# A change to a kernel

A Trainium2 kernel in raw Bass. Each change is traced through the code before it is run; then its result is given, and at the end why.

## The inputs

From the reference program:

~~~python
kernel_name = 'mk_gnn_resnorm_d2_gnn_r8_3ee653'
~~~

The reference program's inputs, by name, type and shape:

~~~text
x: float32 [6250, 64]
src: int32 [200000]
dst: int32 [200000]
edge_type_32: int32 [200000]
edge_weight: float32 [200000]
L0_gnn_weight: float32 [4, 64, 64]
L0_gnn_w_comp: float32 [32, 4]
L0_gnn_bias: float32 [64]
L1_gnn_W: float32 [64, 64]
L1_gnn_b: float32 [64]
~~~

## The kernel

This version passes the check below. Parts that the changes do not touch are left out, as marked.

~~~python
import concourse.bass as bass
from concourse import mybir
from contextlib import ExitStack
N = 6250
E = 200000
D = 64
R = 32
B = 4
P = 128
CH = 8
U = 3
WIN = 44
CHUNKS = -(-E // P)
ITERS = CHUNKS // (CH * U)
TAIL = CHUNKS - ITERS * CH * U
GROUPS = ITERS * U + 1
BLOCKS = -(-CHUNKS // P)
LEFT = CHUNKS - (BLOCKS - 1) * P
TURN = 4
TURNS = -(-BLOCKS // TURN)
STEPS = (ITERS + 1) * U
TILES = -(-N // P)
WB = 107
NPAD = TILES * P + max(WIN, WB)
BATCH_TILES = (7, 7, 7, 7, 7, 6, 4, 4)
BATCHES = len(BATCH_TILES)
BATCH = max(BATCH_TILES)
FIRST_TILE = [sum(BATCH_TILES[:b]) for b in range(BATCHES + 1)]
HALF = B // 2
EXTRA = -(-N // WIN)
DENSE = U * CH
QUAD = 4
QUADS = CH // QUAD
QUARTERS = U * QUADS
DENSE_CHUNKS = ITERS * DENSE
SPREAD = 7
LANE = P // QUAD
LEAST = 91
BLK = TILES * WB
KEYS = TILES * SPREAD
REACH = SPREAD - 1
OWN = SPREAD - 2
OVER = 4
DENSE_OF = [range(s * CH, s * CH + CH) for s in range(U)]
PAIRS = DENSE // 2
NODES_OF = [OWN] * (DENSE - 1) + [SPREAD]
LAST_BANK = (DENSE - 1) % 4
ROUND = 12582912.0
TURNED_AT = (11, 20, 29, 39, 48, 56, 61)
FIRST_APPLIED = TURNED_AT[0]
FIRST_REGULAR = 5
FIRST_STEPS = FIRST_REGULAR * U
TWO_HOTS = (5, 8, 12)
FIRST_KEYS_AT = (2, 4, 10)
LATER_KEYS_AT = (12, 21, 30, 40, 49)
KEY_PIECES = [(0, 1), (1, 4), (5, 10)] + [(15 + 10 * m, 10) for m in range(5)]
MOST_KEYS = 10
CHECKED_AT = TURNED_AT[-1]
OPEN = (8, 18, 27, 36, 46, 54, 59)
QUOTA = {1: (1, 1, 1), 2: (1, 1, 1), 3: (2, 1, 2), 4: (3, 2, 2), 5: (3, 3, 3), 6: (3, 3, 3)}
AHEAD_FROM = 5
SLOT = BATCH * P
EARLY_SLOTS = (TILES - BATCH_TILES[-1]) * P // SLOT
FREED_BY = [min(b for b in range(BATCHES) if FIRST_TILE[b + 1] * P >= (v + 1) * SLOT) for v in range(EARLY_SLOTS)]
BANKS = 4
FETCHES = 4
MIXED_UNTIL = FIRST_REGULAR
FETCH_UNTIL = TURNED_AT[1] + 2
FETCHED = [i for i in range(FETCHES, FETCH_UNTIL) if i % FETCHES == FETCHES - 1]
FETCHED_ROWS = (24, 40, 32, 32)
# ... lines 71 to 76 stand in the diff
def tiles_done(b):
    return FIRST_TILE[batches_done(b)]
def first_hots():
    found, unit = {}, 0
    for step in range(2, FIRST_STEPS):
        found[step] = list(range(unit, unit + (2 if step in TWO_HOTS else 1)))
        unit = found[step][-1] + 1
    assert unit == FIRST_STEPS + 1
    return found
def apart(blocks):
    return [blocks[n] for m in range(0, len(blocks), 4) for n in (m + 1, m + 3, m, m + 2) if n < len(blocks)]
LATE = (4, 6, 14, 16, 18, 28)
NORMS_OF_Y = ((0, 1), (2, 3), (4, 5), (6,), (7,))
def plan_visits():
    steps, waiting = {}, []
    for i in range(ITERS):
        last = max([e for e in QUOTA if TURNED_AT[e] + 2 <= i], default=0)
        if last and i == TURNED_AT[last] + 2:
            seen = 0 if last == 1 else OPEN[last - 1]
            of_entered = [(b, k, k + 1, k == batches_done(b) > 0) for b in apart(range(seen, OPEN[last])) for k in range(batches_done(b), last + 1)]
            of_seen = [(b, last, last + 1, False) for b in apart(range(seen))]
            waiting = of_entered + waiting + of_seen if last >= AHEAD_FROM else waiting + of_seen + of_entered
        for s in range(U):
            n = QUOTA[last][s] if last else 0
            steps[i * U + s], waiting = waiting[:n], waiting[n:]
    late, joined = waiting[:LATE[-1]], [b for b, _, _, _ in waiting[LATE[-1]:]]
    assert all(unit[1:] == (BATCHES - 2, BATCHES - 1, False) for unit in waiting)
    rest = []
    for b in apart(range(TURNED_AT[-1])) + apart(range(TURNED_AT[-1], ITERS)):
        first = batches_done(b) if b >= OPEN[-1] else BATCHES - 1
        if b in joined:
            rest.append((b, BATCHES - 2, BATCHES, False))
        else:
            rest += [(b, k, k + 1, b >= OPEN[-1] and k == first) for k in range(first, BATCHES)]
    return steps, late, rest
VISITS, LEFT_OVER, REST = plan_visits()
UNITS = [unit for step in range(ITERS * U) for unit in VISITS[step]] + LEFT_OVER + REST
BEGUN = [sum(len(VISITS[m]) for m in range(n)) for n in range(ITERS * U + 1)]
REST_AT = len(UNITS) - len(REST)
LATE_AT = BEGUN[-1]
UNIT_WORDS = [(FIRST_TILE[end] - FIRST_TILE[k] + bool(with_partial)) * WB for _, k, end, with_partial in UNITS]
LATE_SLOT = max(UNIT_WORDS[LATE_AT:])
SLOTS = 27
COMPLETES = [max(n for n, (b, _, _, _) in enumerate(REST) if b < at) for at in TURNED_AT]
OVER_AT = 26
TAIL_AT = 40
KEPT_AT = {0: (40, 48), 10: (48, 56), 20: (56, 65)}
TRANSFORM_AFTER = [max(n + 1, OVER_AT + 5 * b + 2) for b, n in enumerate(COMPLETES)]
TAKE_AFTER = [n + 1 for n in TRANSFORM_AFTER]
BEGIN_AFTER = [min(n + 1, len(REST) - 1) for n in TAKE_AFTER]
NORM_AFTER = [min(n + 2, len(REST) - 1) for n in TAKE_AFTER]
EPS = 1e-5
# ... lines 129 to 134 stand in the diff
LAST = N - (TILES - 1) * P
def gnn_two_layers(nc, x, src, dst, etype, eweight, w0, w_comp, bias0, w1, bias1, out):
    f32 = mybir.dt.float32
    i32 = mybir.dt.int32
    bf16 = mybir.dt.bfloat16
    u8 = mybir.dt.uint8
    f16 = mybir.dt.float16
    ALU = mybir.AluOpType
    ACT = mybir.ActivationFunctionType
    AX = mybir.AxisListType
    table = nc.dram_tensor("x1_table", (TILES * P, D), f32, kind="Internal").ap()
    block_table = nc.dram_tensor("block_table", (ITERS * P, BLK), f32, kind="Internal").ap()
    partial_table = nc.dram_tensor("partial_table", (ITERS * P, WB), f32, kind="Internal").ap()
    edge_arrays = (src, dst, etype, eweight)
    SRC, DST, TYPE, WEIGHT = range(4)
    COLUMN = {SRC: 0, DST: 1, WEIGHT: 2}
    ctx = ExitStack()
    with ctx:
        def sb(name, shape, dt=f32):
            return ctx.enter_context(nc.sbuf_tensor(name, shape, dt))
        def pb(name, shape):
            return ctx.enter_context(nc.psum_tensor(name, shape, f32))
        def sem(name):
            return ctx.enter_context(nc.semaphore(name))
        ident = sb("ident", [P, P])
        ones = sb("ones", [P, P])
        lo = sb("lo", [P, 2])
        hi = sb("hi", [P, 2])
        span = sb("span", [P, 2])
        first_base = sb("first_base", [P, GROUPS])
        base_int = sb("base_int", [1, GROUPS], i32)
        max_span = sb("max_span", [P, 1])
        n_further = sb("n_further", [P, 1])
        no_node = sb("no_node", [P, P], bf16)
        over_of = sb("over_of", [P, 2])
        over_top = sb("over_top", [P, 8])
        over_ok = sb("over_ok", [P, OVER])
        over_chunk = sb("over_chunk", [1, OVER], i32)
        over_node = sb("over_node", [1, OVER], i32)
        over_idx = sb("over_idx", [P, OVER], i32)
        over_weights = sb("over_weights", [P, OVER])
        n_passes = sb("n_passes", [1, 1], i32)
        next_first = sb("next_first", [P, 2, 4], i32)
        worst = sb("worst", [P, 2])
        edges = sb("edges", [P, 3, CHUNKS])
        sources, dests, weights = (edges[:, COLUMN[a], :] for a in (SRC, DST, WEIGHT))
        idx = sb("idx", [P, U, CH], i32)
        gathered_rows = sb("gathered_rows", [P, U, CH, D + 4])
        y_room = gathered_rows[:, 1, :, :].rearrange("p c f -> p (c f)")[:, 0:BATCH * D].rearrange("p (t f) -> p t f", f=D)
        type_rows = sb("type_rows", [P, 2, QUARTERS, P], i32)
        type_hot = sb("type_hot", [P, U, 2, P], bf16)
        chunk_hits = sb("chunk_hits", [P, CH, SPREAD])
        chunk_factors = sb("chunk_factors", [P, 2, CH, LANE])
        window_row = sb("window_row", [P, B, WIN])
        window_keys = sb("window_keys", [P, QUADS, GROUPS])
        places = sb("places", [P, 2, QUADS, B, WIN])
        parts = sb("parts", [P, 2, QUADS, D])
        node_of_row = sb("node_of_row", [P, 1])
        basis_of_row = sb("basis_of_row", [P, 1])
        row_number = sb("row_number", [P, 1])
        tail_local = sb("tail_local", [P, TAIL])
        tail_starts = sb("tail_starts", [P, TAIL])
        offsets_room = sb("offsets_room", [65, ITERS * DENSE], i32)
        offsets = offsets_room[0:1, :].rearrange("p (i j) -> p i j", j=DENSE)
        listed_rows = offsets_room[32:32 + len(FETCHED), 0:P]
        fetched_rows = sb("fetched_rows", [P, D])
        LO_WORDS, NODE_WORDS, KEY_WORDS = 3 * PAIRS * P, PAIRS * KEYS, DENSE_CHUNKS // 2
        first_room = sb("first_room", [P, LO_WORDS + NODE_WORDS + 6 * KEY_WORDS])
        lo_room = first_room[:, 0:LO_WORDS]
        node_room = first_room[:, LO_WORDS:LO_WORDS + NODE_WORDS]
        key_words_at = [LO_WORDS + NODE_WORDS + q * KEY_WORDS for q in range(4)]
        hi_key, lo_key, node_key = (first_room[:, at:at + KEY_WORDS].bitcast(f16).rearrange("p (i j) -> p i j", j=DENSE)
                                    for at in key_words_at[0:3])
        starts = sb("starts", [P, ITERS, DENSE], mybir.dt.int16)
# ... lines 209 to 234 left out
        assert setup_at[0] <= LO_WORDS + NODE_WORDS
# ... lines 236 to 240 left out
        assert hits_at + CH * WIN <= LO_WORDS + NODE_WORDS and KEY_WORDS * 3 >= CHUNKS + GROUPS
# ... lines 242 to 274 left out
        assert (SLOTS - EARLY_SLOTS - n_room_slots) * LATE_SLOT <= LO_WORDS + NODE_WORDS + 6 * KEY_WORDS
# ... lines 276 to 280 left out
        for u, (b, k, end, with_partial) in enumerate(UNITS):
# ... lines 282 to 284 left out
                v = u % sum(freed_by <= opened for freed_by in FREED_BY)
            else:
                v = (EARLY_SLOTS + u - BEGUN[-1]) % SLOTS
            assert UNIT_WORDS[u] <= (SLOT if v < EARLY_SLOTS else LATE_SLOT)
            slot_of.append(v)
            used_last.append(free_at.get(v))
            free_at[v] = u
            loads_of[v] += 32 if with_partial else 16
            loads_until.append(loads_of[v])
        step_of_unit = [step for step in range(ITERS * U) for _ in VISITS[step]]
        loads_at, loads_begun = {step: [] for step in range(ITERS * U)}, 0
        for u in range(BEGUN[-1]):
            freed = (TURNED_AT[FREED_BY[slot_of[u]]] + 1) * U + 1 if used_last[u] is None else step_of_unit[used_last[u]]
            loads_begun = max(loads_begun, freed + 1, step_of_unit[u] - 2, UNITS[u][0] * U + 3 * U)
            assert loads_begun <= step_of_unit[u]
            loads_at[loads_begun].append(u)
        TOGETHER = BATCH * max(len(of) for of in NORMS_OF_Y)
        stats = sb("stats", [P, TOGETHER, 6])
        mean = sb("mean", [P, TOGETHER])
        half_diff = sb("half_diff", [P, TOGETHER])
        var_eps = sb("var_eps", [P, TOGETHER])
        std = sb("std", [P, TOGETHER])
        rstd = sb("rstd", [P, TOGETHER])
        neg_mean_rstd = sb("neg_mean_rstd", [P, TOGETHER])
        inv_deg = sb("inv_deg", [P, TILES])
        deg_scratch = sb("deg_scratch", [P, TILES])
        types_ps = pb("types_ps", [P, 512])
        coefs_ps = pb("coefs_ps", [P, 512])
        turn_ps = [types_ps, coefs_ps]
        partial_ps = coefs_ps[:, 64:64 + WB]
        dve_ps = pb("dve_ps", [P, 512])
        type_of_row = dve_ps[:, 0:1]
        win_iota = dve_ps[:, R:R + WIN]
        key_words = dve_ps[:, R + WIN:R + WIN + KEYS]
        key_iota = key_words.bitcast(f16).rearrange("p (v t) -> p v t", t=2)
        coef_w = dve_ps[:, 420:420 + CH * B].rearrange("p (c b) -> p c b", b=B)
        w_now_words = dve_ps[:, 460:460 + 3 * DENSE // 2].bitcast(i32)
        w_now = dve_ps[:, 460:460 + 3 * DENSE // 2].bitcast(bf16).rearrange("p (w j) -> p w j", w=3)
        key_now = dve_ps[:, 496:496 + QUADS]
        chunk_iota = dve_ps[:, R:R + SPREAD]
        sums_ps = [pb(f"sums_ps{s}", [P, 512]) for s in range(U)]
        node_ps = pb("node_ps", [P, 512])
        visit_ps = [coefs_ps[:, at:at + WB] for at in (176, 284, 392)]
        dense_ps = [pb("dense_ps", [P, 512]), node_ps, types_ps, sums_ps[2]]
        window_ps, parts_ps = sums_ps[0], sums_ps[1]
        over_ps = sums_ps[2]
        over_sums = coefs_ps[0:D, 0:OVER]
        tail_sums = partial_ps[0:D, 0:WIN]
        y_ps = [window_ps, parts_ps]
        x_loaded = sem("x_loaded")
        params_loaded = sem("params_loaded")
        dst_loaded = sem("dst_loaded")
        consts_ready = sem("consts_ready")
        pool_step = sem("pool_step")
        params_zeroed = sem("params_zeroed")
        diag_ready = sem("diag_ready")
        bases_spread = sem("bases_spread")
        passes_ready = sem("passes_ready")
        start_step = sem("start_step")
        bases_read = sem("bases_read")
        base_ready = sem("base_ready")
        base_again = sem("base_again")
        rows_loaded = {a: sem(f"rows_loaded{a}") for a in (SRC, DST, WEIGHT)}
        rows_are_float = {a: sem(f"rows_are_float{a}") for a in (SRC, DST)}
        types_loaded = [sem(f"types_loaded{r}") for r in range(2)]
        type_step = sem("type_step")
        wc_step = sem("wc_step")
        wc_ready = sem("wc_ready")
        sources_ready = sem("sources_ready")
        first_rows_loaded = sem("first_rows_loaded")
        weights_ready = sem("weights_ready")
        acc_zeroed = sem("acc_zeroed")
        rows_turned = sem("rows_turned")
# ... lines 358 to 363 stand in the diff
        rows_listed = sem("rows_listed")
        bytes_listed = sem("bytes_listed")
        rows_fetched = [sem(f"rows_fetched{r}") for r in range(2)]
        types_hot = sem("types_hot")
        coefs_ready = sem("coefs_ready")
        hits_ready = sem("hits_ready")
        coefs_weighted = sem("coefs_weighted")
        factors_ready = sem("factors_ready")
        group_summed = sem("group_summed")
        window_added = sem("window_added")
        nodes_out = sem("nodes_out")
        nodes_read = sem("nodes_read")
        h_step = sem("h_step")
        y_preset = sem("y_preset")
        deg_step = sem("deg_step")
        stats_ready = sem("stats_ready")
        norm_step = sem("norm_step")
        var_ready = sem("var_ready")
        std_ready = sem("std_ready")
        norm_ready = sem("norm_ready")
        bias_ready = sem("bias_ready")
        x1_normed = sem("x1_normed")
        y_normed = sem("y_normed")
        normed = [x1_normed, y_normed]
        x1_step = sem("x1_step")
        early_step = sem("early_step")
        early_ready = sem("early_ready")
        x1_turned = sem("x1_turned")
        self_added = sem("self_added")
        upper_cleared = sem("upper_cleared")
        ones_row_set = sem("ones_row_set")
        x1_stored = sem("x1_stored")
        nexts_loaded = sem("nexts_loaded")
        test_step = sem("test_step")
        firsts_ready = sem("firsts_ready")
        row_counted = sem("row_counted")
        rows_known = sem("rows_known")
        keys_spread = sem("keys_spread")
        window_keys_ready = sem("window_keys_ready")
        chunks_local = sem("chunks_local")
        rows_read = sem("rows_read")
        part_copied = sem("part_copied")
        key_taken = sem("key_taken")
        place_ready = sem("place_ready")
        starts_spread = sem("starts_spread")
        windows_known = sem("windows_known")
        starts_copied = sem("starts_copied")
        starts_ready = sem("starts_ready")
        offsets_ready = sem("offsets_ready")
        room_zeroed = sem("room_zeroed")
        room_free = sem("room_free")
        key_step = sem("key_step")
        lo_hots_ready = sem("lo_hots_ready")
        hots_ready = sem("hots_ready")
        key_iota_ready = sem("key_iota_ready")
        weights_taken = sem("weights_taken")
        dense_summed = sem("dense_summed")
        chunk_copied = sem("chunk_copied")
        tail_zeroed = sem("tail_zeroed")
        blocks_stored = [sem(f"blocks_stored{r}") for r in range(2)]
        block_applied = sem("block_applied")
        partial_taken = sem("partial_taken")
        partials_stored = [sem(f"partials_stored{r}") for r in range(2)]
        tail_gathered = sem("tail_gathered")
        tail_weighed = sem("tail_weighed")
        unit_loaded = [sem(f"unit_loaded{v}") for v in range(len(slots))]
        unit_read = sem("unit_read")
        unit_added = sem("unit_added")
        tail_summed = sem("tail_summed")
        tail_added = sem("tail_added")
        over_step = sem("over_step")
        overs_known = sem("overs_known")
        overs_spread = sem("overs_spread")
# ... lines 437 to 445 left out
        WHOLE = 16 * CH
        PER_PASS = [ITERS * WHOLE + (16 * TAIL if s == 0 else 0) for s in range(U)]
        FREE = 2 * U + 1
        FREE_BANKS = 3
        FREE_HOTS = DENSE
# ... lines 451 to 453 left out
        ALL_HOTS = DENSE_CHUNKS + FREE_HOTS
# ... lines 455 to 485 left out
        def load_rows(queue, a):
            to = edge_rows[:, COLUMN[a], :, :] if a == WEIGHT else edge_rows[:, COLUMN[a], :, :].bitcast(i32)
            rows = edge_arrays[a].rearrange("(c e) -> c e", e=P)
            whole = (BLOCKS - 1) * P
            cuts = (0, TURN, BLOCKS - 1) if a == SRC else (0, BLOCKS - 1)
            for t0, t1 in zip(cuts, cuts[1:]):
                loaded = first_rows_loaded if (a, t0) == (SRC, 0) else rows_loaded[a]
                queue.dma_start(to[:, t0:t1, :], rows[t0 * P:t1 * P, :].rearrange("(t p) e -> p t e", p=P)).then_inc(loaded, 16)
            queue.wait_ge(room_zeroed, 1)
            for p0, p1 in even(LEFT):
                queue.dma_start(to[p0:p1, BLOCKS - 1, :], rows[whole + p0:whole + p1, :]).then_inc(rows_loaded[a], 16)
        def load_unit(queue, u):
            b, k, end, with_partial = UNITS[u]
            v = slot_of[u]
            if used_last[u] is not None:
# ... lines 501 to 507 left out
            else:
                queue.wait_ge(dense_summed, ALL_HOTS)
# ... lines 510 to 516 left out
        def _(sp):
# ... lines 518 to 541 left out
            for r in range(2):
                sp.sem_inc(blocks_stored[r], 16)
                sp.sem_inc(partials_stored[r], 16 * FIRST_PARTIAL[r])
            passes = load_passes(sp)
            early = load_early(sp)
            def list_rows():
                of_fetched = src[0:(FETCHED[-1] + 1) * DENSE * P].rearrange("(m e) -> m e", e=FETCHES * DENSE * P)[1:, (FETCHES * DENSE - 1) * P:]
                sp.dma_start(listed_rows, of_fetched).then_inc(rows_listed, 16)
            def fetch_rows(i):
                m, v = divmod(i, FETCHES)
                if m < 1 or m > len(FETCHED):
                    return
                n = m - 1
                if v == 0 and n:
                    sp.wait_ge(rows_read, FETCHED[n - 1] * U + U + FREE)
                first = sum(FETCHED_ROWS[:v])
                for r in range(first, first + FETCHED_ROWS[v], REGISTERS):
                    end = min(r + REGISTERS, first + FETCHED_ROWS[v])
                    _, found = nc.values_load_multi_w_load_instructions(
                        listed_rows[n:n + 1, r:end], engines=[mybir.EngineType.SP], min_val=0, max_val=(N - 1) * D * 4,
                        skip_runtime_bounds_check_because="sources are rows of x, as the reference takes them")
# ... lines 563 to 567 left out
            def load_types(k, i, r):
                sp.wait_ge(types_hot, (k * (ITERS + 1) + i) * U + 1)
                for c in range(4):
                    rows = whole_types[bass.ds(i, 1), :, c, :].rearrange("i q e -> (i q) e").unsqueeze(0).to_broadcast([R, QUARTERS, P])
                    sp.dma_start(type_rows[R * c:R * c + R, r, :, :], rows).then_inc(types_loaded[r], 16)
            def load_last_types(k, r):
                sp.wait_ge(types_hot, (k * (ITERS + 1) + ITERS) * U + 1)
                for c in range(TAIL):
                    sp.dma_start(type_rows[R * c:R * c + R, r, 0, :], last_types[c:c + 1, :].to_broadcast([R, P])).then_inc(types_loaded[r], 16)
                sp.sem_inc(types_loaded[r], TYPE_LOADS - 16 * TAIL)
            def store_block(b, h):
                done = tiles_done(h)
                sp.wait_ge(chunk_copied, b * DENSE + DENSE + FREE_BANKS)
                sp.dma_start(block_table[bass.ds(b * P, P), done * WB:BLK],
                             blocks_out[:, h % 2, done:TILES, :].rearrange("p h w -> p (h w)")).then_inc(blocks_stored[h % 2], 16)
            def store_partial(b, h):
                sp.wait_ge(partial_taken, b + 1)
                sp.dma_start(partial_table[bass.ds(b * P, P), :], partials[:, h % 2, :]).then_inc(partials_stored[h % 2], 16)
            with sp.If(early == 1):
                list_rows()
                for i in range(2):
                    load_types(0, i, i)
                sp.wait_ge(bytes_listed, 1)
                for i in range(FIRST_REGULAR):
                    load_types(0, i + 2, i % 2)
                    fetch_rows(i)
                    store_block(i, i)
                for i in range(FIRST_REGULAR, ITERS):
                    if i < ITERS - 2:
                        load_types(0, i + 2, i % 2)
                    elif i == ITERS - 2:
                        load_last_types(0, i % 2)
                    fetch_rows(i)
                    if tiles_done(i - 1):
                        store_partial(i - 1, i - 1)
                    if i == ITERS - 1:
                        for u in range(LATE_AT, LATE_AT + n_room_slots):
                            load_unit(sp, u)
                    store_block(i, i)
                for u in range(LATE_AT + n_room_slots, LATE_AT + SLOTS):
                    load_unit(sp, u)
                store_partial(ITERS - 1, ITERS - 1)
                for u in range(LATE_AT + SLOTS, len(UNITS)):
                    load_unit(sp, u)
            with sp.If(early == 0):
                with sp.Fori(0, passes) as k:
                    for i in range(2):
                        load_types(k, i, i)
                    with sp.Fori(0, ITERS // 2 - 1) as m:
                        for r in range(2):
                            load_types(k, m * 2 + (r + 2), r)
                    load_types(k, ITERS - 1, 0)
                    load_last_types(k, 1)
                sp.sem_inc(room_free, 1)
            sp.wait_ge(y_normed, BATCHES)
            sp.dma_start(out[FIRST_TILE[-2] * P:(TILES - 1) * P, :].rearrange("(t p) f -> p t f", p=P),
                         h_nodes[:, FIRST_TILE[-2]:TILES - 1, :]).then_inc(y_stored, 16)
            for p0, p1 in even(LAST):
                sp.dma_start(out[(TILES - 1) * P + p0:(TILES - 1) * P + p1, :], h_nodes[p0:p1, TILES - 1, :]).then_inc(y_stored, 16)
            sp.wait_ge(y_stored, 16 * (BATCHES + 2))
        @block.gpsimd
        def _(pool):
            nc.gpsimd.memset(ones[:, 0:P], 1.0).then_inc(pool_step, 1)
            nc.gpsimd.memset(ident[:, :], 0.0).then_inc(pool_step, 1)
            pool.wait_ge(pool_step, 2)
            nc.gpsimd.affine_select(out=ident[:, :], in_=ident[:, :], compare_op=ALU.not_equal, fill=1.0, base=0,
                                    pattern=[[-1, P]], channel_multiplier=1).then_inc(consts_ready, 1)
            nc.gpsimd.iota(row_number[:, :], pattern=[[0, 1]], base=0, channel_multiplier=1,
                           allow_small_or_imprecise_dtypes=True).then_inc(row_counted, 1)
            nc.gpsimd.iota(window_row[:, :, :], pattern=[[0, B], [1, WIN]], base=1, channel_multiplier=0,
                           allow_small_or_imprecise_dtypes=True).then_inc(row_counted, 1)
            nc.gpsimd.iota(places[:, 0, 0, :, :], pattern=[[SPREAD, B], [0, WIN]], base=0, channel_multiplier=0,
                           allow_small_or_imprecise_dtypes=True).then_inc(row_counted, 1)
            nc.gpsimd.iota(type_steps, pattern=[[0, 4], [1, R]], base=0, channel_multiplier=0,
                           allow_small_or_imprecise_dtypes=True).then_inc(consts_ready, 1)
            nc.gpsimd.iota(win_iota_sb[:, :], pattern=[[1, WIN]], base=0, channel_multiplier=0,
                           allow_small_or_imprecise_dtypes=True).then_inc(consts_ready, 1)
            nc.gpsimd.iota(win_steps, pattern=[[WIN, EXTRA]], base=WIN, channel_multiplier=0,
                           allow_small_or_imprecise_dtypes=True).then_inc(consts_ready, 1)
            nc.gpsimd.iota(chunk_number, pattern=[[P * CH, 2], [1, CH]], base=1, channel_multiplier=CH,
                           allow_small_or_imprecise_dtypes=True).then_inc(consts_ready, 1)
# ... lines 649 to 658 stand in the diff
            for s in range(U):
                gather_group(s, s, CH, x[:, :])
# ... lines 661 to 678 stand in the diff
                pool.wait_ge(group_summed, kk * STEPS + FREE)
                pool.sem_inc(gathers_begun, 1)
                pool.inc_swdge_sem(rows_gathered, PER_PASS, mode="sub")
                pool.drain().then_inc(counts_reset, 1)
            def gather_all(layer, k):
                step0 = (k + passes if layer else k) * STEPS
                rows = table[:, :] if layer else x[:, :]
                if layer:
                    reset_counts(k + passes)
                    for s in range(U):
                        gather_group(step0 + s, s, CH, rows)
                else:
                    with pool.If(k > 0):
                        reset_counts(k)
                        for s in range(U):
                            gather_group(step0 + s, s, CH, rows)
                with pool.Fori(1, ITERS) as i:
                    for s in range(U):
                        gather_group(step0 + i * U + s, s, CH, rows)
                gather_group(step0 + ITERS * U, 0, TAIL, rows)
            with pool.If(early == 0):
                with pool.Fori(0, passes) as k:
                    gather_all(0, k)
            def preset(b):
                ts = tiles_of(b)
                pool.wait_ge(x1_normed, b + 1)
                nc.gpsimd.tensor_tensor(h_nodes[:, ts, :], x_nodes[:, ts, 0:D], bias1_bc[:, :].unsqueeze(1).to_broadcast([P, BATCH_TILES[b], D]),
                                        ALU.add).then_inc(y_preset, 1)
            pool.wait_ge(params_loaded, 16 * N_PARAMS)
            with pool.If(early == 1):
                pool.wait_ge(blocks_stored[0], 16 * ((ITERS + 1) // 2) + 16)
                pool.wait_ge(block_applied, ITERS)
                for b in range(BATCHES):
                    preset(b)
                pool.wait_ge(x1_stored, 16 * BATCHES)
                pool.wait_ge(rows_read, ALL_SUMMED)
                pool.wait_ge(over_weighed, 1)
                for m in range(OVER):
                    pool.indirect_dma_start(gathered_rows[:, 2, m, 0:D], None, table[:, :],
                                            bass.IndirectOffsetOnAxis(ap=over_idx[:, m:m + 1], axis=0)).then_inc(over_gathered, 16)
                for c in range(TAIL):
                    pool.indirect_dma_start(gathered_rows[:, 0, c, 0:D], None, table[:, :],
                                            bass.IndirectOffsetOnAxis(ap=idx[:, 0, c:c + 1], axis=0)).then_inc(tail_gathered, 16)
            with pool.If(early == 0):
                pool.wait_ge(room_free, 1)
                for b in range(BATCHES):
                    preset(b)
                pool.wait_ge(x1_stored, 16 * BATCHES)
                with pool.Fori(0, passes) as k:
                    gather_all(1, k)
        @block.scalar
        def _(act):
            load_rows(act, SRC)
            rows = edge_rows[:, SRC, :, :]
            def take_sources(m):
                t = m * TURN
                n = min(TURN * P, CHUNKS - t * P)
                act.wait_ge(rows_turned, m + 1)
                nc.scalar.copy(sources[:, t * P:t * P + n], turn_ps[m % 2][:, 0:n]).then_inc(sources_ready, 1)
            def index_group(done, step, g, s, chunks, count):
                act.wait_ge(done, slot_is_free(step))
                nc.scalar.copy(idx[:, s, 0:chunks], sources[:, bass.ds(g * CH, chunks)]).then_inc(idx_ready, count)
            act.wait_ge(first_rows_loaded, 16)
            nc.scalar.copy(rows[:, 0:TURN, :], rows[:, 0:TURN, :].bitcast(i32)).then_inc(rows_are_float[SRC], 1)
            take_sources(0)
            act.wait_ge(sources_ready, 1)
            for s in range(U):
                index_group(rows_read, s, s, s, CH, 1)
            edge = P * CH
            act.dma_start(next_first[:, 0, :], dst[edge:edge + P * edge].rearrange("(g e) -> g e", e=edge)[:, 0:4]).then_inc(nexts_loaded, 16)
            last = GROUPS - 2 - P
            act.dma_start(next_first[0:last, 1, :],
                          dst[(P + 1) * edge:(P + 1 + last) * edge].rearrange("(g e) -> g e", e=edge)[:, 0:4]).then_inc(nexts_loaded, 16)
            act.dma_start(next_first[last:last + 1, 1, 0:1],
# ... lines 753 to 756 left out
            nc.scalar.copy(rows[:, TURN:BLOCKS - 1, :], rows[:, TURN:BLOCKS - 1, :].bitcast(i32)).then_inc(rows_are_float[SRC], 1)
            nc.scalar.copy(rows[0:LEFT, BLOCKS - 1, :], rows[0:LEFT, BLOCKS - 1, :].bitcast(i32)).then_inc(rows_are_float[SRC], 1)
            act.wait_ge(rows_loaded[DST], 48)
            rows = edge_rows[:, COLUMN[DST], :, :]
            nc.scalar.copy(rows[:, 0:BLOCKS - 1, :], rows[:, 0:BLOCKS - 1, :].bitcast(i32)).then_inc(rows_are_float[DST], 1)
            nc.scalar.copy(rows[0:LEFT, BLOCKS - 1, :], rows[0:LEFT, BLOCKS - 1, :].bitcast(i32)).then_inc(rows_are_float[DST], 1)
# ... lines 763 to 831 left out
            def copy_chunk(b, h, j, offset):
# ... lines 833 to 835 left out
                act.wait_ge(dense_summed, n + 1 + FREE_HOTS)
# ... lines 837 to 843 left out
            with act.If(early == 1):
# ... lines 845 to 858 left out
                for i in range(FIRST_REGULAR, ITERS):
                    turned = TURNED_AT.index(i - 1) if i - 1 in TURNED_AT else None
                    for s in range(U):
                        if s == 0:
                            begin_block(i, i // 2, i)
                        if turned is not None and s == 1:
                            act.wait_ge(norm_ready, turned + 1)
                        if turned is not None and s == 2:
                            clear_upper(turned)
                        for j, offset in zip(DENSE_OF[s], offsets_of(i, s)):
                            copy_chunk(i, i, j, offset)
                            v = j - DENSE_OF[s].start
                            if turned is not None and s == 2 and v == 0:
# ... lines 872 to 877 left out
                            if turned is not None and s == 1 and v < BATCH_TILES[turned]:
# ... lines 879 to 881 left out
                        if turned is not None and s == 1:
                            store_x1(turned)
                        if turned is not None and s == 2:
# ... lines 885 to 901 left out
            with act.If(early == 0):
                with act.Fori(0, passes) as k:
                    with act.Fori(0, ITERS) as i:
# ... lines 905 to 916 left out
                with act.Fori(0, passes) as k:
                    step0 = (k + passes) * STEPS
                    with act.Fori(0, ITERS) as i:
# ... lines 920 to 929 left out
        def _(pe):
            pe.sem_inc(group_summed, FREE)
            pe.sem_inc(rows_read, FREE)
            pe.sem_inc(dense_summed, FREE_HOTS)
            pe.sem_inc(block_applied, FIRST_APPLIED)
            pe.wait_ge(consts_ready, 1)
            def turn_rows(a, banks):
                for m in banks:
# ... lines 938 to 944 left out
                    for t in range(m * TURN, min(m * TURN + TURN, BLOCKS)):
                        rows = min(P, CHUNKS - t * P)
                        at = t % TURN * P
                        last = nc.tensor.transpose(turn_ps[n % 2][:, at:at + rows], edge_rows[0:rows, COLUMN[a], t, :], ident[0:rows, 0:rows])
# ... lines 949 to 1007 left out
            def sum_chunk(b, h, j):
# ... lines 1009 to 1012 left out
                values = NODES_OF[j] * TILES
                main = dense_ps[j % 4][:, 0:values]
                seam = dense_ps[(j + 1) % 4][:, 0:TILES]
                for w in range(3):
                    last = nc.tensor.matmul(main, lo_hot[:, w, j // 2, :, j % 2], node_hot[:, j // 2, 0:values, j % 2],
                                            start=(j == 0 and w == 0), stop=(w == 2), skip_group_check=True)
                    if w == 0 and (j == LAST_BANK or b == 0 and j < LAST_BANK):
                        nc.tensor.matmul(dense_ps[j % 4][:, values:values + TILES], no_node[:, :], no_node[:, 0:TILES],
                                         start=False, stop=True, skip_group_check=True)
                last.then_inc(dense_summed, 1)
# ... lines 1023 to 1027 left out
            def sum_parts(step, s, q, use, chunks, count, fetched=None, part=None):
                first, end = part or (0, chunks)
                pe.wait_ge(rows_gathered[s], use)
                if fetched is not None and end == chunks:
# ... lines 1032 to 1034 left out
                for c in range(first, end):
                    lane, k = c % QUAD * LANE, c // QUAD
                    rows = fetched_rows[:, :] if fetched is not None and c == chunks - 1 else gathered_rows[:, s, c, 0:D]
                    last = nc.tensor.matmul(parts_ps[lane:lane + LANE, D * k:D * k + D], chunk_factors[:, q, c, :],
                                            rows, start=True, stop=True)
# ... lines 1040 to 1067 left out
            def sum_group(layer, step, s, q, use, chunks, count):
                pe.wait_ge(rows_gathered[s], use)
# ... lines 1070 to 1146 left out
            with pe.If(early == 1):
                def look_up(i, s):
                    look_up_coefs(i * U + s, s, CH, 1)
                def sum_rows(i, s, q, part=None):
                    last = s == U - 1
                    use = i * WHOLE + WHOLE - 16 * sum(last and at <= i for at in FETCHED)
                    sum_parts(i * U + s, s, q, use, CH, 1, FETCHED.index(i) if last and i in FETCHED else None, part)
# ... lines 1154 to 1182 left out
                for i in range(FIRST_REGULAR, ITERS):
# ... lines 1184 to 1186 left out
                    for s in range(U):
# ... lines 1188 to 1194 left out
                        if turns is not None and s == 1:
                            pe.wait_ge(nodes_read, turns + 1)
                        if turned is not None and s == 2:
# ... lines 1198 to 1220 left out
                        if turns is not None and s == 0:
                            pe.wait_ge(window_added, (i - 1) * U + 1 + FREE)
                            transform(0, turns, parts_ps)
                        if turned is not None and s > 0:
# ... lines 1225 to 1239 left out
                sum_parts(ITERS * U, 0, 1, ITERS * WHOLE + 16 * TAIL, TAIL, U)
# ... lines 1241 to 1262 left out
            with pe.If(early == 0):
                pe.wait_ge(starts_copied, 1)
                with pe.Fori(0, passes) as k:
                    pe.wait_ge(counts_reset, k + 1)
                    pe.sem_inc(passes_begun, 1)
                    with pe.Fori(0, ITERS) as i:
                        for s in range(U):
                            look_up_coefs(k * STEPS + i * U + s, s, CH, 1)
                            sum_group(0, k * STEPS + i * U + s, s, s % 2, i * WHOLE + WHOLE, CH, 1)
                    look_up_coefs(k * STEPS + ITERS * U, 0, TAIL, U)
                    sum_group(0, k * STEPS + ITERS * U, 0, 0, ITERS * WHOLE + 16 * TAIL, TAIL, U)
# ... lines 1274 to 1283 left out
                with pe.Fori(0, passes) as k:
                    kk = k + passes
                    pe.wait_ge(counts_reset, kk + 1)
                    pe.sem_inc(passes_begun, 1)
                    with pe.Fori(0, ITERS) as i:
                        for s in range(U):
                            sum_group(1, kk * STEPS + i * U + s, s, s % 2, i * WHOLE + WHOLE, CH, 1)
                    sum_group(1, kk * STEPS + ITERS * U, 0, 0, ITERS * WHOLE + 16 * TAIL, TAIL, U)
# ... lines 1292 to 1297 left out
        def _(dve):
# ... lines 1299 to 1307 left out
            dve.sem_inc(window_added, FREE)
            dve.sem_inc(chunk_copied, FREE_BANKS)
            dve.sem_inc(hots_ready, 1)
            dve.sem_inc(place_ready, 1)
            dve.sem_inc(part_copied, 1)
            dve.sem_inc(types_hot, FREE_TYPES)
            dve.sem_inc(partial_taken, FIRST_APPLIED)
            dve.sem_inc(coefs_weighted, 1)
            dve.sem_inc(factors_ready, 1)
# ... lines 1317 to 1419 left out
            whole = GROUPS - 1
            dve.wait_ge(keys_spread, 1)
            nc.vector.scalar_tensor_tensor(window_keys[:, :, 0:whole], window_ps[:, 0:QUADS * GROUPS].rearrange("p (k g) -> p k g", g=GROUPS)[:, :, 0:whole],
                                           node_of_row[:, 0:1], first_base[:, 0:whole].unsqueeze(1).to_broadcast([P, QUADS, whole]), ALU.add, ALU.subtract)
            nc.vector.scalar_tensor_tensor(window_keys[0:TAIL * LANE, 0, whole:GROUPS], window_ps[0:TAIL * LANE, whole:GROUPS],
                                           node_of_row[0:TAIL * LANE, 0:1], first_base[0:TAIL * LANE, whole:GROUPS], ALU.add,
# ... lines 1426 to 1495 left out
            def make_keys(piece):
# ... lines 1497 to 1522 left out
                assert at[0] == KEY_STEPS
            def make_hots(b, s):
# ... lines 1525 to 1528 left out
                def compared(values):
                    return key_iota[:, 0:values, :].unsqueeze(1).to_broadcast([P, q1 - q0, values, 2])
                def keys(array, values):
                    of_pairs = array[:, bass.ds(b, 1), j0:j1].rearrange("p i (q t) -> p (i q) t", t=2)
                    return of_pairs.unsqueeze(2).to_broadcast([P, q1 - q0, values, 2])
# ... lines 1534 to 1540 left out
                dve.wait_ge(dense_summed, n + min(j1 + 1, DENSE))
                nc.vector.tensor_tensor(lo_hot[:, 2, q0:q1, :, :], compared(P), keys(lo_key, P), ALU.is_equal).then_inc(lo_hots_ready, 1)
                nc.vector.tensor_tensor(carry_hot[:, q0:q1, :, :], compared(TILES), keys(hi_key, TILES), ALU.is_equal)
                for a, e in ((q0, q1),) if j1 < DENSE else ((q0, q1 - 1), (q1 - 1, q1)):
                    values = max(NODES_OF[2 * a:2 * e]) * TILES
                    of_pairs = node_key[:, bass.ds(b, 1), 2 * a:2 * e].rearrange("p i (q t) -> p (i q) t", t=2)
                    nc.vector.tensor_tensor(node_hot[:, a:e, 0:values, :], key_iota[:, 0:values, :].unsqueeze(1).to_broadcast([P, e - a, values, 2]),
                                            of_pairs.unsqueeze(2).to_broadcast([P, e - a, values, 2]), ALU.is_equal)
# ... lines 1549 to 1553 left out
            def compare_types(k, use, r, s, chunks, count):
                halves, rows = -(-chunks // 4), min(chunks, 4) * R
                dve.wait_ge(types_loaded[r], (k * TYPE_TURNS + use + 1) * TYPE_LOADS)
                nc.vector.tensor_tensor(type_hot[0:rows, s, 0:halves, :], type_rows[0:rows, r, 2 * s:2 * s + halves, :],
                                        type_of_row[0:rows, :].unsqueeze(2).to_broadcast([rows, halves, P]),
# ... lines 1559 to 1623 left out
            def first_windows(done):
                whole = (GROUPS - 1) * CH
                nc.vector.tensor_copy(base[:, :], first_base[0:1, :]).then_inc(done, 1)
                nc.vector.tensor_copy(base_int[:, :], first_base[0:1, :]).then_inc(done, 1)
                nc.vector.tensor_tensor(local_dst[:, 0:whole].rearrange("p (g c) -> p g c", c=CH),
                                        dests[:, 0:whole].rearrange("p (g c) -> p g c", c=CH),
                                        first_base[:, 0:GROUPS - 1].unsqueeze(2).to_broadcast([P, GROUPS - 1, CH]),
                                        ALU.subtract).then_inc(done, 1)
                nc.vector.tensor_tensor(local_dst[:, whole:CHUNKS], dests[:, whole:CHUNKS],
# ... lines 1633 to 1662 left out
            def end_norm(layer, b):
# ... lines 1664 to 1673 left out
                if b < (len(NORMS_OF_Y) if layer else BATCHES) - 1:
                    step(nc.vector.scalar_tensor_tensor(neg_mean_rstd[:, of], mean[:, of], -1.0, rstd[:, of], ALU.mult, ALU.mult), 11)
                    dve.sem_inc(norm_ready, 1)
# ... lines 1677 to 1707 left out
            def take_y(b, bank):
# ... lines 1709 to 1711 left out
                rows = bank[:, 0:n * (D + 1)].rearrange("p (t f) -> p t f", t=n)
                invert_degs(inv_deg[:, ts], rows[:, :, D], deg_scratch[:, ts], 3 * b)
                nc.vector.tensor_tensor(y_room[:, 0:n, :], rows[:, :, 0:D], inv_deg[:, tiles_of(b)].unsqueeze(2).to_broadcast([P, n, D]), ALU.mult).then_inc(nodes_read, 1)
# ... lines 1715 to 1727 left out
            with dve.If(early == 1):
# ... lines 1729 to 1779 left out
                def list_over():
                    dve.wait_ge(over_step, 6)
                    _, chunks = nc.values_load_multi_w_load_instructions(
                        over_chunk[0:1, 0:OVER], engines=[mybir.EngineType.DVE], min_val=0, max_val=DENSE_CHUNKS - 1,
                        skip_runtime_bounds_check_because="a chunk's number is one of 1 to DENSE_CHUNKS, or 0 where none is listed")
# ... lines 1785 to 1794 left out
                def add_over(u):
                    _, nodes = nc.values_load_multi_w_load_instructions(
                        over_node[0:1, 0:OVER], engines=[mybir.EngineType.DVE], min_val=0, max_val=N + SPREAD,
                        skip_runtime_bounds_check_because="a node of a listed chunk is one of N, and the first chunk's first stands where none is listed")
# ... lines 1799 to 1821 left out
                for i in range(FIRST_REGULAR, ITERS):
# ... lines 1823 to 1825 left out
                    for s in range(U):
                        step = i * U + s
                        if s == 1 and turns is not None:
# ... lines 1829 to 1836 left out
                        if s == 0 and turned is not None:
# ... lines 1838 to 1842 left out
                        if s == 0 and turns is not None:
# ... lines 1844 to 1848 left out
                        if s == 1 and turns is not None:
                            begin_norm(0, turns)
                        if i == FIRST_REGULAR + 1 and s == 0:
# ... lines 1852 to 1908 left out
            with dve.If(early == 0):
# ... lines 1910 to 1913 left out
                with dve.Fori(0, passes) as k:
                    step0 = k * STEPS
                    with dve.Fori(0, ITERS // 2) as m:
# ... lines 1917 to 1942 left out
                with dve.Fori(0, passes) as k:
                    step0 = (k + passes) * STEPS
                    with dve.Fori(0, ITERS) as i:
# ... lines 1946 to 1975 left out
~~~

## The check

Each version is built for the chip and then run in the instruction-level simulator with its race detector on. The run must end, and the outputs must be finite and agree with the reference within bounds. A version can fail by a data race, a semaphore race, a deadlock, NaN or inf, wrong values, a read of memory that it has not written, or a refusal by the build. The simulator fills memory that was never written with NaN and refuses most reads of bytes that still belong to an earlier tile.

## Change 1, to the kernel above

~~~diff
--- before.py
+++ after.py
@@ -71,6 +71,7 @@
 REGISTERS = 16
 NEAR = 4
 KEPT = 8
+GATHERED_BEHIND = {4: 7}
 KEPT_FROM = ITERS * U - 5
 def batches_done(b):
     return sum(at <= b for at in TURNED_AT)
@@ -129,6 +130,7 @@
 TINY = 1.1754943508222875e-38
 assert TAKE_AFTER[-1] <= NORM_AFTER[-1] < len(REST)
 assert sum(FETCHED_ROWS) == P and len(FETCHED) <= 32 and FETCHED[-1] < ITERS - 1
+assert 2 * FETCHES > FIRST_REGULAR + 1 and max(GATHERED_BEHIND.values()) <= 2 * CH
 assert 0 < TAIL <= CH and FIRST_TILE[-1] == TILES and GROUPS <= 2 * P
 assert len(TURNED_AT) == BATCHES - 1 and sum(n for _, n in KEY_PIECES) == ITERS
 assert (B * SPREAD) <= LANE and TAIL <= QUAD and N - 1 + WB <= NPAD
@@ -358,6 +360,7 @@
         edges_ready = sem("edges_ready")
         idx_ready = sem("idx_ready")
         gathers_begun = sem("gathers_begun")
+        gathers_paced = sem("gathers_paced")
         counts_reset = sem("counts_reset")
         passes_begun = sem("passes_begun")
         rows_gathered = [sem(f"rows_gathered{s}") for s in range(U)]
@@ -649,10 +652,13 @@
             nc.gpsimd.memset(gathered_rows[:, :, :, D:D + 1], 1.0).then_inc(consts_ready, 1)
             nc.gpsimd.iota(key_iota_f, pattern=[[1, KEYS], [0, 2]], base=0, channel_multiplier=0,
                            allow_small_or_imprecise_dtypes=True).then_inc(consts_ready, 1)
-            def gather_group(step, s, chunks, rows):
+            def gather_group(step, s, chunks, rows, behind_dense=False):
                 pool.wait_ge(idx_ready, step + 1)
                 pool.sem_inc(gathers_begun, 1)
                 for j in range(chunks):
+                    if behind_dense and j in GATHERED_BEHIND:
+                        pool.wait_ge(dense_summed, step * CH + (FREE_HOTS - CH + GATHERED_BEHIND[j]))
+                        pool.sem_inc(gathers_paced, 1)
                     pool.indirect_dma_start(gathered_rows[:, s, j, 0:D], None, rows,
                                             bass.IndirectOffsetOnAxis(ap=idx[:, s, j:j + 1], axis=0)
                                             ).then_inc(rows_gathered[s], 16)
@@ -661,18 +667,20 @@
             pool.sem_inc(counts_reset, 1)
             early = load_early(pool)
             with pool.If(early == 1):
-                def gather_iter(m, v, chunks):
+                def gather_iter(m, v, chunks, behind_dense=False):
                     for s in range(U):
-                        gather_group(m * (FETCHES * U) + (v * U + s), s, chunks[s], x[:, :])
+                        gather_group(m * (FETCHES * U) + (v * U + s), s, chunks[s], x[:, :], behind_dense)
                 whole, but_one = (CH, CH, CH), (CH, CH, CH - 1)
                 for v in range(1, FETCHES):
                     gather_iter(0, v, whole)
-                with pool.Fori(1, len(FETCHED) + 1) as m:
+                for v in range(FETCHES):
+                    gather_iter(1, v, but_one if v == FETCHES - 1 else whole)
+                with pool.Fori(2, len(FETCHED) + 1) as m:
                     for v in range(FETCHES):
-                        gather_iter(m, v, but_one if v == FETCHES - 1 else whole)
+                        gather_iter(m, v, but_one if v == FETCHES - 1 else whole, True)
                 with pool.Fori(FETCHED[-1] + 1, ITERS) as i:
                     for s in range(U):
-                        gather_group(i * U + s, s, CH, x[:, :])
+                        gather_group(i * U + s, s, CH, x[:, :], True)
                 gather_group(ITERS * U, 0, TAIL, x[:, :])
             passes = load_passes(pool)
             def reset_counts(kk):
~~~

### Trace

1. Hunks in order.
- New constant `GATHERED_BEHIND = {4: 7}`.
- New assert on `2 * FETCHES` and on the largest value of that dict.
- New semaphore `gathers_paced`.
- `gather_group` gains `behind_dense`. Before gather j=4 it waits on `dense_summed` and increments `gathers_paced`. Buffers: `gathered_rows[:, s, j, 0:D]`, `idx[:, s, j]`. Semaphore: `rows_gathered[s]`.
- `gather_iter` passes the flag on. Trip m=1 is peeled without the flag, m from 2 has it, and the loop from `FETCHED[-1] + 1` has it.

2. Constants. CHUNKS = ceil(200000/128) = 1563, ITERS = 1563//24 = 65, TAIL = 3. FETCHES = 4 and FETCH_UNTIL = 20+2 = 22, so FETCHED = [7, 11, 15, 19] and its length is 4. Both asserts hold: 8 > 6, and 7 <= 16.

3. Are all iterations still gathered once, in order? Iteration 0 comes from the three initial `gather_group(s, s, CH, x[:, :])`. Iterations 1 to 3 come from `gather_iter(0, v, whole)`. The peeled m=1 gives steps 12+3v+s, so iterations 4 to 7, with `but_one` at 7. `Fori(2, 5)` gives 8 to 19, with `but_one` at 11, 15 and 19. `Fori(20, 65)` gives the rest, and the tail follows at step 195. The per-slot totals in `use = i * WHOLE + WHOLE - 16 * sum(...)` match: at i=7, s=2 the count is 8*128-16 = 1008, and seven gathers of the last group bring 7*128+112 = 1008. Closed.

4. What does the new wait ask? The threshold is step*8 + (24-8+7) = step*8+23. `pe.sem_inc(dense_summed, FREE_HOTS)` gives 24 and each `sum_chunk` adds 1 through `last.then_inc(dense_summed, 1)`. So it asks for step*8-1 dense chunks.
- First trip, step 24: value 215, so 191 chunks, which is all but the last chunk of step 23.
- Middle, step 100: value 823, so 799 chunks, all but the last of step 99.
- Last, step 194: value 1575, so 1551 chunks of 1560. `ALL_HOTS` = 1560+24 = 1584, so the value is reached in total.

5. Does the dense stream at step n really work on chunks 8n to 8n+7, or does it lag? `DENSE_OF` is `range(s * CH, s * CH + CH)` and ScalarE calls `copy_chunk(i, i, j, offset)` over `DENSE_OF[s]` in iteration i. Before FIRST_REGULAR the stream starts late: `first_hots` begins with unit 0 at step 2 and doubles at steps 5, 8 and 12. From step 2 to 14 that is 13+3 = 16 units, 0 to 15, as the assert `unit == FIRST_STEPS + 1` says. From step 15 the hot factors are thus one unit ahead. The flagged gathers start at step 24, past this phase. The peeled trip keeps steps 12 to 23 unpaced, which covers the lagging part, so a pace wait never meets it.

6. Can Pool and TensorE wait on each other? TensorE needs the rows of step t in `sum_parts` through `pe.wait_ge(rows_gathered[s], use)`. These rows need dense chunk 8t-2, which belongs to step t-1. A cycle exists only if TensorE calls `sum_rows` for step t before that chunk. After the loop only `sum_parts(ITERS * U, 0, 1, ...)` is printed, between lines left out. If rows were summed a step ahead, the tail's sum would fall inside the last step; its place after the loop speaks for rows of step t being summed in step t or with a lag. The exact interleaving in lines 1184 to 1239 is left out, so this is supported but not fully shown.

7. Do the producers of the dense stream depend on gather t? VectorE `make_hots` waits `dense_summed` at `n + min(j1 + 1, DENSE)`. For unit u this is roughly the first chunk of unit u-2, which is earlier than the paced point. Hots of unit t-1 are made around step t-2, and what VectorE may need before them are sums of rows up to about t-2, whose gathers are paced by dense t-3. ScalarE frees the dense banks in its step t-1. Its index copy for a later step waits on `rows_read` of the step three before; only an index copy for step t+3 inside step t-1 would need rows t, and that would already hold ScalarE until TensorE ends step t. The dependence runs strictly backwards in steps on the printed lines.

8. Does the fetched chunk interact? SP waits `rows_read` and writes `fetched_rows`, and it uses neither Pool's queue nor `gathers_paced`. `but_one` has seven chunks, so j=4 exists in every flagged group. SP's `load_types` and `store_block` wait on `types_hot` and `chunk_copied`, which still come from VectorE and ScalarE. Nothing new there.

9. Semaphore race? `dense_summed` is raised only by TensorE: the initial `sem_inc`, then matmul increments. The Trainium skill's TensorE page states that MATMULs complete in program order, so a value names one prefix of chunks. Pool adds a reader only. `gathers_paced` is raised by Pool alone, (12+45)*3 = 171 times, and no printed line waits on it. The printed list plus `unit_loaded` comes to under 200 semaphores, against the 256 on the core, of which some are reserved.

10. Data race on `gathered_rows` or `idx`? Group t still begins only after `pool.wait_ge(idx_ready, step + 1)`, which follows `act.wait_ge(done, slot_is_free(step))`. Splitting the group after four gathers only delays j=4 to 7. `idx[:, s, :]` must stay intact until they have completed. Its next writer waits for `rows_read` of this step, which needs all eight gathers' increments. On `rows_gathered[s]` the full count is still required, and no later group of that slot can start first. Closed.

11. Branches and build. The early==0 path calls `gather_group` with the default flag. `step*CH` with a loop register is an affine expression, like `b * DENSE + DENSE + FREE_BANKS` in waits. `FREE_HOTS` is defined before the Pool block and `dense_summed` already exists. The tail gather and the table gathers are unpaced.

12. Weighing. Nothing found removes an ordering, changes an index or alters values. The riskiest access is the wait at j=4 for step*8+23, where a cycle would need TensorE to consume rows of step t before dense chunk 8t-2. The tail's `sum_parts(ITERS * U, ...)` placed after the loop is the line that speaks against it, and peeling m=1 keeps the wait out of the start-up lag. The remaining doubt is the unseen interleaving. The forecast is a pass, with deadlock as the only serious alternative.

Verdict before the run: it passes the check (chance of passing: 84 in 100).

### Result

The version passed the check. It also gave the right result on a Trainium2 chip.

## Why change 1 passed

A near version failed with a semaphore race:

~~~text
SemaphoreRace: Pool (I-2804) waits for semaphore $133 rows_gathered0 >= 144, which can be met by Pool (I-2798) (incremented it to 144) and also by Pool (I-2801) (incremented it to 160): on hardware the wait may pass after either.
~~~

From that version to this one (the hunks that bear on the fault; 2 others are left out):

~~~diff
--- before.py
+++ after.py
@@ -72,5 +72,5 @@
 NEAR = 4
 KEPT = 8
-IN_FLIGHT = 2
+GATHERED_BEHIND = {4: 7}
 KEPT_FROM = ITERS * U - 5
 def batches_done(b):
@@ -651,10 +653,11 @@
             nc.gpsimd.iota(key_iota_f, pattern=[[1, KEYS], [0, 2]], base=0, channel_multiplier=0,
                            allow_small_or_imprecise_dtypes=True).then_inc(consts_ready, 1)
-            def gather_group(step, s, chunks, rows, landed=None):
+            def gather_group(step, s, chunks, rows, behind_dense=False):
                 pool.wait_ge(idx_ready, step + 1)
                 pool.sem_inc(gathers_begun, 1)
                 for j in range(chunks):
-                    if landed is not None and j >= IN_FLIGHT:
-                        pool.wait_ge(rows_gathered[s], landed + 16 * (j - IN_FLIGHT + 1))
+                    if behind_dense and j in GATHERED_BEHIND:
+                        pool.wait_ge(dense_summed, step * CH + (FREE_HOTS - CH + GATHERED_BEHIND[j]))
+                        pool.sem_inc(gathers_paced, 1)
                     pool.indirect_dma_start(gathered_rows[:, s, j, 0:D], None, rows,
                                             bass.IndirectOffsetOnAxis(ap=idx[:, s, j:j + 1], axis=0)
@@ -665,25 +668,18 @@
             early = load_early(pool)
             with pool.If(early == 1):
-                def gather_iter(m, v, chunks):
+                def gather_iter(m, v, chunks, behind_dense=False):
                     for s in range(U):
-                        landed = (m * FETCHES + v) * WHOLE
-                        if s == U - 1:
-                            landed = m * (FETCHES * WHOLE - 16) + (v * WHOLE + 16)
-                        gather_group(m * (FETCHES * U) + (v * U + s), s, chunks[s], x[:, :], landed)
+                        gather_group(m * (FETCHES * U) + (v * U + s), s, chunks[s], x[:, :], behind_dense)
                 whole, but_one = (CH, CH, CH), (CH, CH, CH - 1)
                 for v in range(1, FETCHES):
-                    for s in range(U):
-                        gather_group(v * U + s, s, CH, x[:, :], v * WHOLE)
+                    gather_iter(0, v, whole)
                 for v in range(FETCHES):
                     gather_iter(1, v, but_one if v == FETCHES - 1 else whole)
                 with pool.Fori(2, len(FETCHED) + 1) as m:
                     for v in range(FETCHES):
-                        gather_iter(m, v, but_one if v == FETCHES - 1 else whole)
+                        gather_iter(m, v, but_one if v == FETCHES - 1 else whole, True)
                 with pool.Fori(FETCHED[-1] + 1, ITERS) as i:
                     for s in range(U):
-                        landed = i * WHOLE
-                        if s == U - 1:
-                            landed = i * WHOLE - 16 * len(FETCHED)
-                        gather_group(i * U + s, s, CH, x[:, :], landed)
+                        gather_group(i * U + s, s, CH, x[:, :], True)
                 gather_group(ITERS * U, 0, TAIL, x[:, :])
             passes = load_passes(pool)
~~~

The change holds Pool back in the middle of a group, so it could break through the value on which it waits. Here that is `pool.wait_ge(dense_summed, step * CH + (FREE_HOTS - CH + GATHERED_BEHIND[j]))`. In the printed lines, `dense_summed` gets 24 from `pe.sem_inc(dense_summed, FREE_HOTS)` and then one per chunk from `last.then_inc(dense_summed, 1)`. The Trainium skill's TensorE page says that MATMULs complete in program order, so each value names one prefix of chunks. At step 24 the wait asks for 215, which is 191 chunks, all before that step.

The near version paced by `pool.wait_ge(rows_gathered[s], landed + 16 * (j - IN_FLIGHT + 1))`. In slot 0 of iteration 1, `landed` is 128 and j = 2 gives 144, the message's value. Gathers j = 0 and j = 1 were both in flight on that semaphore, likely I-2798 and I-2801, so their increments can fill the count in either order. The deciding rule comes from the message and is supported by the skill's DMA page: DMAs in flight that share a semaphore can meet a wait before the earlier one has landed. The passing version waits on `rows_gathered` only for full groups (`use = i * WHOLE + WHOLE - 16 * sum(...)`).

The trace in hindsight. The forecast was right. Step 9 decided it: it named TensorE as the only raiser of `dense_summed` and used in-order MATMUL completion; step 10 added that `rows_gathered[s]` is still awaited only in full. Two details are loose: step 10 says all eight gathers, but a `but_one` group has seven in slot 2, and step 11 compares the wait with `b * DENSE + DENSE + FREE_BANKS`, whose `b` is a Python number in the printed calls. The recount agrees: thresholds 215, 823 and 1575 against a final 1584, 171 increments of `gathers_paced`, and 1008 for iteration 7 in slot 2. Steps 6 and 7 rested on left-out interleaving and on the left-out value of `n` in `make_hots`. Step 10's next writer of `idx` also rested on left-out calls. The run settles their open doubt, a cycle between Pool and TensorE: none occurred in the simulator, and the chip gave the right result.

To carry over. When a change paces DMA gathers inside a group, check whether the awaited semaphore is raised by several DMAs still in flight, where a partial count names none of them, or by in-order matmuls. Then check that the awaited count belongs to work that does not need the held gathers.
